# A change to a kernel

A Trainium2 kernel in raw Bass. Each change is traced through the code before it is run; then its result is given, and at the end why.

## The inputs

From the reference program:

~~~python
kernel_name = 'mk_seq_preln_d1_jaxref_r4_21e067'
~~~

The reference program's inputs, by name, type and shape:

~~~text
L0_attn_x: float32 [8, 512, 256]
L0_attn_Wq: float32 [512, 256]
L0_attn_Wk: float32 [512, 256]
L0_attn_Wv: float32 [1024, 256]
L0_attn_Wa: float32 [1024, 256]
L0_attn_ba: float32 [1024]
L0_attn_Wb: float32 [8, 256]
L0_attn_bb: float32 [8]
L0_attn_Wg: float32 [1024, 256]
L0_attn_Wo: float32 [256, 1024]
L0_attn_qc_w: float32 [512, 1, 4]
L0_attn_qc_b: float32 [512]
L0_attn_kc_w: float32 [512, 1, 4]
L0_attn_kc_b: float32 [512]
L0_attn_vc_w: float32 [1024, 1, 4]
L0_attn_vc_b: float32 [1024]
L0_attn_ln_w: float32 [128]
L0_attn_ln_b: float32 [128]
L0_ffn_wqkv: float32 [2, 256, 1536]
L0_ffn_q_scale: float32 [2, 64]
L0_ffn_k_scale: float32 [2, 64]
L0_ffn_wo: float32 [2, 512, 256]
L0_ffn_ln_g: float32 [2, 256]
L0_ffn_ln_b: float32 [2, 256]
L0_ffn_w1: float32 [2, 256, 1364]
L0_ffn_b1: float32 [2, 1364]
L0_ffn_w2: float32 [2, 682, 256]
L0_ffn_b2: float32 [2, 256]
~~~

## The kernel

This version passes the check below. Parts that the changes do not touch are left out, as marked.

~~~python
from contextlib import ExitStack
import concourse.bass as bass
from concourse import mybir
F32 = mybir.dt.float32
BF16 = mybir.dt.bfloat16
ALU = mybir.AluOpType
ACT = mybir.ActivationFunctionType
AX = mybir.AxisListType
P = 128
B, T, C = 8, 512, 256
KC = C // P
H, DK, DV, TAPS = 8, 64, 128, 4
EPS = 1e-5
WT, CT, ST = 32, 16, 4
NW, NCH, NSUB = T // WT, T // CT, CT // ST
MCH = WT // CT
NC_ = H // 2 * B
NG = NC_ // 4
TW = B * WT
# ... lines 20 to 22 left out
    def run(self, ins):
        self.k += 1
        ins.then_inc(self.sem, 1)
        self.eng.wait_ge(self.sem, self.k)
# ... lines 27 to 41 left out
        def sb(name, shape, dt=F32):
            return ctx.enter_context(nc.sbuf_tensor("n_" + name, shape, dt))
# ... lines 44 to 49 left out
        x_in = sb("x_in", [P, 2, T // P, C])
        x_t = sb("x_t", [P, 2, KC, T])
        cen = sb("cen", [P, KC, T])
        sq = sb("sq", [P, KC, T])
        std = sb("std", [P, T])
        rstd = sb("rstd", [P, T])
# ... lines 56 to 60 left out
        mean_w = sb("mean_w", [P, P])
        eps = sb("eps", [P, 1])
# ... lines 63 to 66 left out
        consts_in, consts = sem("consts_in"), sem("consts")
# ... lines 68 to 70 left out
        var_done, std_done, normed = sem("var_done"), sem("std_done"), sem("normed")
# ... lines 72 to 78 left out
        def nth(it, u, k=1, per=1):
# ... lines 80 to 197 left out
def recurrence(nc, wq, wk, wv, wa, ba, cw_qk, cb_qk, cw_v, cb_v, ident, row_mask, xn_d, beta_d, betak_d, o_d):
    HP = H // 2
    QO, GO = (0, 1, 3, 6), (None, 10, 11, 13)
# ... lines 201 to 208 left out
    with ExitStack() as ctx:
        def sb(name, shape, dt=F32):
            return ctx.enter_context(nc.sbuf_tensor("r_" + name, shape, dt))
        sems = []
        def sem(name):
# ... lines 214 to 220 stand in the diff
        b_a = sb("ba", [P, H])
# ... lines 222 to 227 left out
        raw = sb("raw", [P, SLOTS, B, TAPS - 1 + WT])
        conv = sb("conv", [P, SLOTS, B, WT])
        halo = sb("halo", [P, NCONV, B, TAPS - 1])
# ... lines 231 to 237 stand in the diff
        dec_c = sb("dec_c", [P, 2, NC_, CT + 1])
        c_exp = sb("c_exp", [P, NC_ // 4, 2, DK])
        S = sb("S", [P, NC_, DV])
        W = sb("W", [P, NC_, 2, CT])
        w_rows = sb("w_rows", [P, NG, P])
# ... lines 243 to 250 stand in the diff
        X_PS, T_PS, P_PS, M_PS = bank[0], (bank[1], bank[2]), (bank[3], bank[4]), bank[5]
        XS_PS = (X_PS, M_PS, T_PS[0], T_PS[1])
        CR_PS = (M_PS, T_PS[0], T_PS[1])
        loaded = sem("loaded")
# ... lines 255 to 260 left out
        proj_used, raw_ready, act_done, w_copied, kt_copied, gram_copied, bd_ready, c_ready = (sem(n) for n in (
# ... lines 262 to 264 left out
        xn_in = [sem("xn_in0"), sem("xn_in1")]
# ... lines 266 to 273 left out
            def n(self, per, k, back=0):
                return self.it * (2 * MCH * per) + ((self.q + 1 - back) * per + k)
# ... lines 276 to 282 left out
        with nc.Block() as block:
            @block.sync
            def _(sp):
# ... lines 286 to 300 left out
                sp.dma_start(bt[:, :, :, :].rearrange("p h c t -> p (h c t)"),
                             beta_d[0:1].rearrange("w h j b t -> w (h j b t)").to_broadcast([P, 2 * NC_ * WT]))\
                    .then_inc(bt_in, 16)
                sp.wait_ge(loaded, 11 * 16)
# ... lines 305 to 312 stand in the diff
                init((pool, prod_ready, 4), (pool, kb_ready, 1), (pool, v_ready, 1), (pool, cross_ready, 1),
# ... lines 314 to 320 stand in the diff
                     (dve, cr_used, 8), (dve, conv_done, NCONV), (dve, o_ready, 1))
# ... lines 322 to 328 stand in the diff
                     (pe, xs_done, 4), (pe, cr_done, 8), (pe, gram_done, 2), (pe, kt_done, 2))
        def pe_project(pe, at, i0, i1):
            par = at.par
            for i in range(i0, i1):
                kind, n = TILES[i]
                w_sb = {"q": w_q, "k": w_k, "v": w_v, "a": w_a}[kind]
                if i == 0:
                    pe.wait_ge(xn_in[par], (at.it + at.q // (2 * MCH)) * 16 + 16)
                pe.wait_ge(proj_used, at.w(NT, i - 1))
                for k in range(KC):
                    mm = pe.matmul(P_PS[i % 2][:, 0:TW], w_sb[:, k, n * P:(n + 1) * P], xn_w[:, par, k, :],
                                   start=(k == 0), stop=(k == KC - 1))
                mm.then_inc(proj_done, 1)
        def pe_gq(pe, at, j):
# ... lines 343 to 350 stand in the diff
            pe.wait_ge(w_ready, at.n(4, j + 1))
            for half in range(2):
                if j == 0:
                    pe.wait_ge(cr_used, at.n(8, 8))
                else:
                    pe.wait_ge(w_copied, at.n(8, 2 * (j - 1) + half + 1))
# ... lines 357 to 361 left out
        def pe_cross(pe, at, j):
            if j == 1:
                pe.wait_ge(cross_ready, at.n(1, 1))
                pe.wait_ge(xs_used, at.n(4, 1))
            else:
                pe.wait_ge(xk_used, at.n(3, j - 1))
            for g in range(NG):
                if g % 4 == 0:
                    pe.wait_ge(w_copied, at.n(8, 2 * (j - 1) + g // 4 + 1))
                mm = pe.matmul(X_PS[:, :].rearrange("p (z n) -> p z n", z=4)[:, :, g * 16:(g + 1) * 16],
                               w_rows[:, g, :],
                               cross[:, j - 1, :, :, 4 * g:4 * g + 4, :].rearrange("p k h c t -> p (k h) (c t)"),
                               start=True, stop=True)
            mm.then_inc(x_done, 1)
        def pe_state_read(pe, at, r):
# ... lines 377 to 382 left out
            else:
                pe.wait_ge(s_added, at.n(8, 8, back=1))
# ... lines 385 to 388 left out
            mm.then_inc(xs_done, 1)
# ... lines 390 to 396 stand in the diff
            else:
# ... lines 398 to 402 left out
        def pe_k_rows(pe, at, half):
# ... lines 404 to 410 stand in the diff
                                  bd_k[:, 4 * g:4 * g + 4, :, :].rearrange("p c h s -> p (c h s)"), id_sb[:, :])
            mm.then_inc(kt_done, 1)
        def pe_gram(pe, at, half, first=False):
# ... lines 414 to 420 stand in the diff
                for i in range(4):
                    g = 4 * half + i
# ... lines 423 to 426 left out
        def pe_update(pe, at, f):
            b4, half = f % 4, f // 4
            if f < 2:
                pe.wait_ge(w_copied, at.n(8, 8))
            else:
# ... lines 432 to 439 stand in the diff
            tiles = [(FIRST[4 * at.m + j], FIRST[4 * at.m + j + 1]) for j in range(4)]
# ... lines 441 to 445 left out
            for j in range(4):
                a, b_ = tiles[j]
                if j == 0:
                    a += 2
                mid = min(a + 1, b_)
# ... lines 451 to 453 left out
                if j == 3:
# ... lines 455 to 463 stand in the diff
                if f == 5:
# ... lines 465 to 492 left out
        def act_silu(act, at, i0, i1):
            par = at.par
            for i in range(i0, min(i1, NCONV)):
                kind, n = TILES[i]
                act.wait_ge(conv_done, at.w(NCONV, i + 1))
                if kind == "v":
                    dst = Vw[:, par, n % 2, n // 2 * B:(n // 2 + 1) * B, :]
                else:
                    dst = (Qw if kind == "q" else Kw)[:, par, n * B:(n + 1) * B, :]
                nc.scalar.activation(dst, conv[:, i % SLOTS, :, :], ACT.Silu).then_inc(act_done, 1)
        def act_w(act, at, j):
            for half in range(2):
                act.wait_ge(turned_w, at.n(8, 2 * j + half + 1))
                nc.scalar.activation(w_rows[:, 4 * half:4 * half + 4, :],
                                     T_PS[half][:, :].rearrange("p (g n) -> p g n", g=4), ACT.Copy)\
# ... lines 508 to 515 stand in the diff
            nc.scalar.activation(gram[:, :, 16 * half:16 * half + 16, :].rearrange("p k c t -> p k (c t)"),
                                 M_PS[:, :].rearrange("p (k n) -> p k n", k=2), ACT.Copy).then_inc(gram_copied, 1)
        def act_block_diag(act, own, at, first=False):
            par, t0 = at.par, at.t0
            act.wait_ge(kb_ready, at.w(1, 1))
            if not first:
                act.wait_ge(xs_done, at.n(4, 4, back=1))
                act.wait_ge(kt_done, at.n(2, 2, back=1))
            for hh in range(2):
                rows = slice(64 * hh, 64 * hh + 64)
# ... lines 526 to 564 left out
        def pool_products(pool, own, at, j, first=False):
# ... lines 566 to 584 left out
        def pool_cross(pool, own, at, first=False):
# ... lines 586 to 597 left out
        def pool_decays(pool, own, at, first=False):
# ... lines 599 to 799 left out
def gate_and_project(nc, wg, wo, ln_w, ln_b, w_centre, xn_d, xr_d, o_d, x2_d, xf_d):
    HG = H // 2
    with ExitStack() as ctx:
        def sb(name, shape, dt=F32):
            return ctx.enter_context(nc.sbuf_tensor("g_" + name, shape, dt))
# ... lines 805 to 808 left out
        w_g, w_o = sb("wg", [P, KC, H * DV]), sb("wo", [P, H, C])
        w_cen, mean_v, mean_c = sb("w_cen", [P, P]), sb("mean_v", [P, P]), sb("mean_c", [P, P])
        lw, lb, eps = sb("lw", [P, 1]), sb("lb", [P, 1]), sb("eps", [P, 1])
        o_in = sb("o_in", [P, 2, HG, 2 * TW])
        xn_in = sb("xn_in", [P, 2, KC, TW])
        xr_in = sb("xr_in", [P, 2, KC, TW])
        sq, std, rstd = sb("sq", [P, HG, 2 * TW]), sb("std", [P, HG, 2 * TW]), sb("rstd", [P, 2 * TW])
        dn, z, sg = sb("dn", [P, HG, 2 * TW]), sb("z", [P, 2, 2 * TW]), sb("sg", [P, 2, 2 * TW])
        og = sb("og", [P, 2, HG, 2 * TW])
        x2, xf = sb("x2", [P, 2, KC, TW]), sb("xf", [P, 2, KC, TW])
# ... lines 819 to 825 stand in the diff
        (loaded, consts, cen_done, sq_done, var_done, std_done, dn_done, gate_done, sg_done, z_done, og_done, y_done,
# ... lines 827 to 833 left out
            def n(self, per, k, back=0):
                return self.it * (2 * per) + ((self.q + 1 - back) * per + k)
# ... lines 836 to 839 left out
        def sp_front(sp, at, first=False):
# ... lines 841 to 846 left out
        def sp_back(sp, at, first=False):
# ... lines 848 to 851 left out
        def sp_store(sp, at):
            for s, src, d in ((x2_done, x2, x2_d), (xf_done, xf, xf_d)):
                sp.wait_ge(s, at.n(1, 1))
                sp.dma_start(window(d, at).rearrange("o p k b t -> (o p) (k b t)"),
                             src[:, at.u, :, :].rearrange("p k n -> p (k n)")).then_inc(stored[at.u], 16)
        def pe_centre(pe, at):
            pe.wait_ge(front_in[at.u], at.d(32))
            for g in range(HG):
                pe.wait_ge(dn_done, at.n(HG, g + 1, back=1))
# ... lines 861 to 874 stand in the diff
            pe.wait_ge(x2_done, at.n(1, 0))
            for m in range(KC):
                for n in range(H):
                    g, i = n // 2, n % 2
                    h = 2 * (2 * (g % 2) + i) + g // 2
                    pe.wait_ge(og_done, at.n(HG, g + 1))
# ... lines 881 to 883 left out
        def pe_stat(pe, at, which):
            if which == "mean":
                pe.wait_ge(x2_done, at.n(1, 1))
                pe.wait_ge(stdx_done, at.n(1, 0))
            else:
                pe.wait_ge(sqx_done, at.n(1, 1))
                pe.wait_ge(cenx_done, at.n(1, 1))
            for k in range(KC):
                mm = pe.matmul(M_PS[:, 0:TW], mean_c[:, :], x2[:, at.u, k, :] if which == "mean" else sqx[:, k, :],
                               start=(k == 0), stop=(k == KC - 1))
            mm.then_inc(mean_done if which == "mean" else varx_done, 1)
        def act_squares(act, at):
            for g in range(HG):
                act.wait_ge(cen_done, at.n(HG, g + 1))
                act.wait_ge(var_done, at.n(HG, g + 1, back=1))
                nc.scalar.activation(sq[:, g, :], C_PS[g][:, :], ACT.Square).then_inc(sq_done, 1)
# ... lines 900 to 911 stand in the diff
        def act_norm(act, at):
            act.wait_ge(cenx_done, at.n(1, 1))
            act.wait_ge(varx_done, at.n(1, 0))
            nc.scalar.activation(sqx[:, :, :], cenx[:, :, :], ACT.Square).then_inc(sqx_done, 1)
            act.wait_ge(varx_done, at.n(1, 1))
            act.wait_ge(xf_done, at.n(1, 0))
            nc.scalar.activation(stdx[:, :], M_PS[:, 0:TW], ACT.Sqrt, bias=eps[:, :]).then_inc(stdx_done, 1)
# ... lines 919 to 1036 left out
def local_layer(nc, lay, last, wqkv, wo, w1, b1, w2, b2, ln_g, ln_b, scales, tables, ident, mask, x_src, x_dst, x2_d, out):
    NT4 = T // P
    INNER, D, HPAIRS = H * 64, 64, H // 2
    HIDT = w2.shape[0] // P
    HID = HIDT * P
    def uses(names, size):
        at = {name: n for n, name in enumerate(names)}
        assert len(at) == len(names) and len(names) % size == 0
        return at, size, len(names) // size
    U = range(2)
    mm_uses = []
# ... lines 1048 to 1055 stand in the diff
    SIM = uses([(u, t, r) for u in U for t in range(NT4) for r in range(2)], 2)
    tr_uses = [(k, u, t) for u in U for t in range(NT4) for k in ("qT", "kT")]
# ... lines 1058 to 1067 left out
    TR = uses(tr_uses, 2)
    with ExitStack() as ctx:
        def sb(name, shape, dt=F32):
            return ctx.enter_context(nc.sbuf_tensor(f"f{lay}_{name}", shape, dt))
# ... lines 1072 to 1075 left out
        w_qkv, w_o = sb("wqkv", [P, KC, 3 * INNER]), sb("wo", [P, HPAIRS, C])
        w_1, w_2 = sb("w1", [P, KC, 2 * HID]), sb("w2", [P, HIDT, C])
        b_1, b_2 = sb("b1", [P, 2 * HIDT]), sb("b2", [P, KC])
        l_g, l_b, eps = sb("lg", [P, KC]), sb("lb", [P, KC]), sb("eps", [P, 1])
        id_sb, id16 = sb("id", [P, P]), sb("id16", [P, P], BF16)
        mask_sb = sb("mask", [P, 2 * P], BF16)
# ... lines 1082 to 1095 stand in the diff
        PR = sb("PR", [P, 2, 4, 2 * P])
        PT = sb("PT", [P, 2, 4, 2, P])
        nmax = sb("nmax", [P, 2, 4])
        rsum = sb("rsum", [P, 2, 2, 4])
# ... lines 1100 to 1115 stand in the diff
        x_in, x_st = [sem("x_in0"), sem("x_in1")], [sem("x_st0"), sem("x_st1")]
        mm_done, mm_free = [sem(f"mm_done{i}") for i in range(2)], [sem(f"mm_free{i}") for i in range(2)]
        sim_done, sim_free = [sem(f"sim_done{i}") for i in range(2)], [sem(f"sim_free{i}") for i in range(2)]
        tr_done, tr_free = [sem(f"tr_done{i}") for i in range(2)], [sem(f"tr_free{i}") for i in range(2)]
        class Bank:
            def __init__(self, it, table, banks, done, free, name):
                at, size, per = table
# ... lines 1123 to 1125 left out
            def claim(self, pe):
                pe.wait_ge(self.free, self.mine)
            def written(self, eng):
                eng.wait_ge(self.done, self.mine)
            def released(self, eng):
                eng.wait_ge(self.free, self.mine + 1)
        mm = lambda it, *name: Bank(it, MM, mm_ps, mm_done, mm_free, name)
        tr = lambda it, *name: Bank(it, TR, tr_ps, tr_done, tr_free, name)
        sim = lambda it, *name: Bank(it, SIM, sim_ps, sim_done, sim_free, name)
        def n(it, per, k):
            return it * per + (per + k)
        class Own:
            def __init__(self, eng, sem_):
                self.chain, self.eng = Chain(eng, sem_), eng
            def run(self, ins):
                self.chain.run(ins)
            def order(self, ins, sem_, value):
                ins.then_inc(sem_, 1)
                self.eng.wait_ge(sem_, value)
        TT, RR, FF = 2 * NT4, 4 * NT4, 2 * HIDT
        def before(u, k, step=2, per=2 * NT4):
# ... lines 1147 to 1154 stand in the diff
                for k in range(KC):
# ... lines 1156 to 1158 left out
                m.then_inc(b.done, 1)
        def pe_turn_qk(pe, it, u, t):
            pe.wait_ge(s["qk_ready"], n(it, TT, u * NT4 + t + 1))
            for kind, name in enumerate(("qT", "kT")):
# ... lines 1163 to 1166 left out
                m.then_inc(b.done, 1)
        def pe_sim(pe, it, u, t, r):
            if t == 0 and r == 0:
                tr(it, "qT", u, NT4 - 1).released(pe)
                tr(it, "kT", u, NT4 - 1).released(pe)
            b = sim(it, u, t, r)
# ... lines 1173 to 1183 stand in the diff
                    m = pe.matmul(b.ps[:, hh, i, lo:], id16[:, :], mask_sb[:, lo:], start=False, stop=True,
                                  skip_group_check=True)
            m.then_inc(b.done, 1)
# ... lines 1187 to 1222 left out
        def pe_attention(pe, it, u):
            for k in range(K + 3):
# ... lines 1225 to 1228 left out
                if 2 <= k <= K + 1:
# ... lines 1230 to 1256 stand in the diff
                for part, name in ((1, "g"), (0, "a")):
# ... lines 1258 to 1262 left out
                    m.then_inc(b.done, 1)
# ... lines 1264 to 1281 left out
        def _(sp):
            dmas = ((w_qkv[:, :, :], wqkv.rearrange("(k p) n -> p k n", p=P)), (w_o[:, :, :], wo.rearrange("(k p) n -> p k n", p=P)),
# ... lines 1284 to 1287 left out
                    (cos_t[:, :, :, :].rearrange("p t k d -> p (t k d)"), tables[:, 0:NT4 * 2 * D]),
                    (sin_t[:, :, :, :].rearrange("p t k d -> p (t k d)"), tables[:, NT4 * 2 * D:]))
# ... lines 1290 to 1320 stand in the diff
                sp.wait_ge(s["out_st"], 16 * (B + 1))
        @block.tensor
        def _(pe):
            pe.sem_inc(s["pv_half"], TT)
            pe.wait_ge(s["loaded"], 14 * 16)
            pe.wait_ge(s["consts"], 1)
            with pe.Fori(0, B // 2) as it:
# ... lines 1328 to 1332 left out
                            pe_turn_qk(pe, it, u, t - 1)
# ... lines 1334 to 1340 stand in the diff
                    for u in U:
                        pe_out(pe, it, u)
        @block.scalar
        def _(act):
            own = Own(act, s["own_act"])
            act.wait_ge(s["loaded"], 14 * 16)
            act.wait_ge(s["consts"], 1)
            act.sem_inc(s["nrm_done"], TT)
            act.sem_inc(s["exp_done"], 4 * RR)
            act.sem_inc(s["csq_done"], 2)
# ... lines 1351 to 1363 left out
            def norm(it, u, t):
                i = u * NT4 + t
                act.wait_ge(s["ssq_done"], n(it, TT, i + 1))
# ... lines 1367 to 1377 stand in the diff
                b = sim(it, u, t, r)
                lo = P * halves(t)[0]
# ... lines 1380 to 1392 left out
                act.sem_inc(b.free, 1)
# ... lines 1394 to 1400 stand in the diff
                    for t in range(NT4 + 2):
# ... lines 1402 to 1407 left out
                for u in U:
                    for k in range(K + 3):
                        if k < K:
                            exps(it, u, k)
                        if k >= 4 and k % 2 == 0:
# ... lines 1413 to 1425 stand in the diff
                                                   scale=l_g[:, k:k + 1])
                        own.run(ins) if k == 0 else ins.then_inc(s["hn_ready"], 1)
# ... lines 1428 to 1436 left out
                if last:
                    for u in U:
                        for k in range(4):
                            b = tr(it, "out", u, k)
                            b.written(act)
                            if k == 0:
                                act.wait_ge(s["out_st"], it * 32 + (u * 16 + 16))
                            nc.scalar.activation(out_sb[:, k, :], b.ps[:, 0:C], ACT.Copy).then_inc(b.free, 1)
                own.chain.restart()
        @block.gpsimd
        def _(pool):
            own = Own(pool, s["own_pool"])
            pool.memset(X[:, :, :, 0:1], 0.0)
# ... lines 1450 to 1455 stand in the diff
            for u in U:
                pool.sem_inc(x_st[u], 16)
            if last:
                pool.sem_inc(s["out_st"], 16)
            for b in range(2):
                for f in (mm_free, tr_free, sim_free):
                    pool.sem_inc(f[b], 1)
            def squares(it, u, t):
                i = u * NT4 + t
                mm(it, "q", u, t).released(pool)
# ... lines 1466 to 1477 stand in the diff
                pool.wait_ge(s["inv_done"], n(it, TT, i + 1))
# ... lines 1479 to 1486 stand in the diff
                            rotated(it, u, t)
# ... lines 1488 to 1490 left out
        def _(dve):
            own = Own(dve, s["own_dve"])
# ... lines 1493 to 1498 stand in the diff
                own.run(dve.tensor_tensor(cos_t[:, t, :, :], cos_t[:, t, :, :], sc[:, 0, :, :], ALU.mult))
                own.run(dve.tensor_tensor(sin_t[:, t, :, :], sin_t[:, t, :, :], sc[:, 1, :, :], ALU.mult))
            own.chain.restart()
            def rope(it, u, t):
# ... lines 1503 to 1506 left out
                if tb is not None:
                    tr(it, "kT", ub, tb).written(dve)
                dve.wait_ge(s["rot_used"], n(it, TT, i))
# ... lines 1510 to 1523 stand in the diff
                dve.wait_ge(s["nrm_done"], n(it, TT, i + 1))
                dve.wait_ge(s["qk_ready"], n(it, TT, i - 1))
# ... lines 1526 to 1528 left out
                own.order(dve.tensor_scalar(v[:, 0:H], v[:, 0:H], 8.0, None, ALU.mult), s["inv_done"], n(it, TT, i + 1))
# ... lines 1530 to 1564 left out
            with dve.Fori(0, B // 2) as it:
# ... lines 1566 to 1581 left out
                for u in U:
                    for m_ in range(KC):
                        b = mm(it, "wo", u, m_)
# ... lines 1585 to 1600 stand in the diff
                        b.written(dve)
                        mm(it, "g", u, i).released(dve)
                        if u and i == 0:
                            mm(it, "w2", 0, 1).written(dve)
                        ins = dve.scalar_tensor_tensor(out=hid[:, i, :], in0=b.ps[:, :], scalar=b_1[:, i:i + 1], in1=gel[:, i % 2, :],
# ... lines 1606 to 1616 left out
                        own.order(dve.tensor_tensor(xv, xv, x2[:, :, :], ALU.add), s["fin_done"], n(it, 2, u + 1))
                own.chain.restart()
def program(nc, a, out):
    dram = lambda name, shape: nc.dram_tensor(name, shape, F32, kind="Internal").ap()
# ... lines 1621 to 1625 left out
    x2_d = dram("x2_d", (NW, P, KC, B, WT))
# ... lines 1627 to 1632 left out
    for lay in range(2):
        last = lay == 1
# ... lines 1635 to 1637 left out
def kernel(**inputs):
# ... lines 1639 to 1651 left out
    D, HID, HIDP = 64, g["L0_ffn_w2"].shape[1], 768
# ... lines 1653 to 1657 left out
    both = lambda lo, hi: np.stack([np.concatenate([lo * m, hi * m], 1) for m in (scale, 1.0 / scale)], 1)
# ... lines 1659 to 1679 left out
    for lay in range(2):
# ... lines 1681 to 1685 left out
            f"w2{lay}": np.pad(w("w2"), ((0, HIDP - HID), (0, 0))), f"b2{lay}": tile_cols(w("b2"), KC),
# ... lines 1687 to 1697 left out
~~~

## The check

Each version is built for the chip and then run in the instruction-level simulator with its race detector on. The run must end, and the outputs must be finite and agree with the reference within bounds. A version can fail by a data race, a semaphore race, a deadlock, NaN or inf, wrong values, a read of memory that it has not written, or a refusal by the build. The simulator fills memory that was never written with NaN and refuses most reads of bytes that still belong to an earlier tile.

## Change 1, to the kernel above

~~~diff
--- before.py
+++ after.py
@@ -214,7 +214,7 @@
             sems.append(ctx.enter_context(nc.semaphore("r_" + name)))
             return sems[-1]
         id_sb = sb("id", [P, P])
-        ones = sb("ones", [P, P])
+        ones = sb("ones", [P, 2, P])
         rmask = sb("rmask", [P, NSUB - 1, 2, 4])
         w_q, w_k = sb("wq", [P, KC, H * DK]), sb("wk", [P, KC, H * DK])
         w_v, w_a = sb("wv", [P, KC, H * DV]), sb("wa", [P, KC, H * DV])
@@ -231,7 +231,7 @@
         prod = sb("prod", [P, 2, NC_, NPR])
         bd_qk = sb("bd_qk", [P, NC_, 2, 2, CT])
         bd_k = sb("bd_k", [P, NC_, 2, CT])
-        k_rows = sb("k_rows", [P, NG, P])
+        k_rows = sb("k_rows", [P, NG, 4, P])
         gram = sb("gram", [P, 2, NC_, CT])
         cross = sb("cross", [P, NSUB - 1, 2, 2, NC_, ST])
         dec = sb("dec", [P, 2, NC_, NSUB, ST + 1])
@@ -243,8 +243,9 @@
         Wh = sb("Wh", [P, 2, NC_, 5])
         TB = sb("TB", [P, 2, NC_, ST, ST])
         QB = sb("QB", [P, 2, NC_, ST, ST + 1])
-        xs_tmp = sb("xs_tmp", [P, 2, NC_, CT])
-        tmp = xs_tmp[:, :, :, 0:ST]
+        xs_tmp = QB[:, :, :, :, :].rearrange("p h c t s -> p (h c t s)")[:, 0:2 * NC_ * CT]\
+            .rearrange("p (h c t) -> p h c t", h=2, c=NC_)
+        tmp = sb("tmp", [P, 2, NC_, ST])[:, :, :, :]
         O = sb("O", [P, 2, NC_, WT])
         gq_ps = ctx.enter_context(nc.psum_tensor("r_gq_ps", [P, 2, NC_, NPR], F32))
         bank = [ctx.enter_context(nc.psum_tensor(f"r_bank{i}", [P, 512], F32)) for i in range(6)]
@@ -305,8 +306,9 @@
                 sp.sem_inc(o_out, 16)
             @block.gpsimd
             def _(pool):
-                for t in (S, W, k_rows):
-                    pool.memset(t[:, :, :] if t is not W else W[:, :, :, :], 0.0)
+                pool.memset(S[:, :, :], 0.0)
+                pool.memset(W[:, :, :, :], 0.0)
+                pool.memset(k_rows[:, :, :, :], 0.0)
                 pool.memset(bd_k[:, :, :, :], 0.0)
                 pool.memset(dec[:, :, :, :, :], 1.0)
                 pool.memset(dec_c[:, :, :, :], 1.0).then_inc(zeroed, 1)
@@ -314,7 +316,9 @@
                      (pool, dec_ready, 1))
             @block.vector
             def _(dve):
-                dve.memset(ones[:, :], 1.0)
+                for hh in range(2):
+                    dve.memset(ones[64 * hh:64 * hh + 64, hh, :], 1.0)
+                    dve.memset(ones[64 * (1 - hh):64 * (1 - hh) + 64, hh, :], 0.0)
                 dve.memset(halo[:, :, :, :], 0.0)
                 dve.memset(bd_qk[:, :, :, :, :], 0.0).then_inc(zeroed, 1)
                 init((dve, w_ready, 4), (dve, gq_used, 4), (dve, xk_used, 3), (dve, s_added, 8), (dve, xs_used, 4),
@@ -322,7 +326,7 @@
             @block.scalar
             def _(act):
                 init((act, proj_used, NT), (act, raw_ready, NCONV), (act, act_done, NCONV), (act, w_copied, 8),
-                     (act, kt_copied, 2), (act, gram_copied, 2), (act, bd_ready, 1), (act, c_ready, 4))
+                     (act, kt_copied, 8), (act, gram_copied, 2), (act, bd_ready, 1), (act, c_ready, 4))
             @block.tensor
             def _(pe):
                 init((pe, proj_done, NT), (pe, gq_done, 4), (pe, turned_w, 8), (pe, x_done, 3), (pe, upd_done, 8),
@@ -343,8 +347,8 @@
             pe.wait_ge(prod_ready, at.n(4, j + 1))
             pe.wait_ge(gq_used, at.n(4, j))
             for hh in range(2):
-                mm = pe.matmul(gq_ps[:, hh, :, :].rearrange("p c n -> p (c n)"), ones[64 * hh:64 * hh + 64, :],
-                               prod[64 * hh:64 * hh + 64, j % 2, :, :].rearrange("p c n -> p (c n)"),
+                mm = pe.matmul(gq_ps[:, hh, :, :].rearrange("p c n -> p (c n)"), ones[:, hh, :],
+                               prod[:, j % 2, :, :].rearrange("p c n -> p (c n)"),
                                start=True, stop=True)
             mm.then_inc(gq_done, 1)
         def pe_turn_w(pe, at, j):
@@ -390,7 +394,7 @@
         def pe_decay(pe, at, r):
             pe.wait_ge(c_ready, at.n(4, r // 2 + 1))
             if r == 0:
-                pe.wait_ge(kt_copied, at.n(2, 2, back=1))
+                pe.wait_ge(kt_copied, at.n(8, 8, back=1))
                 pe.wait_ge(xs_used, at.n(4, 2))
             elif r < 3:
                 pe.wait_ge(xs_used, at.n(4, r + 2))
@@ -404,7 +408,7 @@
             if half == 0:
                 pe.wait_ge(cr_used, at.n(8, 7))
             else:
-                pe.wait_ge(kt_copied, at.n(2, 1))
+                pe.wait_ge(kt_copied, at.n(8, 4))
             for i in range(4):
                 g = 4 * half + i
                 mm = pe.transpose(M_PS[:, i * P:(i + 1) * P],
@@ -414,7 +418,7 @@
             if half == 0:
                 pe.wait_ge(bd_ready, at.n(1, 1))
                 if not first:
-                    pe.wait_ge(kt_copied, at.n(2, 2, back=1))
+                    pe.wait_ge(kt_copied, at.n(8, 8, back=1))
             else:
                 pe.wait_ge(gram_copied, at.n(2, 1))
             for kind, src in enumerate((Kb, Qw)):
@@ -432,8 +436,7 @@
                 pe.wait_ge(s_added, at.n(8, f - 1))
             for i in range(4):
                 g = 4 * half + i
-                mm = pe.matmul(T_PS[f % 2][:, i * P:(i + 1) * P], k_rows[32 * b4:32 * b4 + 32, g, :],
-                               w_rows[32 * b4:32 * b4 + 32, g, :], start=True, stop=True)
+                mm = pe.matmul(T_PS[f % 2][:, i * P:(i + 1) * P], k_rows[:, g, b4, :], w_rows[:, g, :], start=True, stop=True)
             mm.then_inc(upd_done, 1)
         def pe_chunk(pe, at):
             nxt, nwin = at.next(), At(at.it, (at.q // MCH + 1) * MCH)
@@ -455,9 +458,9 @@
                     pe_gram(pe, nxt, 0)
                 pe_turn_w(pe, at, j)
                 if j < 3:
+                    pe_project(pe, nwin, mid, b_)
+                    pe_cross(pe, at, j + 1)
                     pe_gq(pe, at, j + 1)
-                    pe_cross(pe, at, j + 1)
-                    pe_project(pe, nwin, mid, b_)
             pe_gram(pe, nxt, 1)
             for f in range(8):
                 pe_update(pe, at, f)
@@ -508,8 +511,10 @@
                     .then_inc(w_copied, 1)
         def act_k_rows(act, at, half):
             act.wait_ge(kt_done, at.n(2, half + 1))
-            nc.scalar.activation(k_rows[:, 4 * half:4 * half + 4, :],
-                                 M_PS[:, :].rearrange("p (g n) -> p g n", g=4), ACT.Copy).then_inc(kt_copied, 1)
+            for b4 in range(4):
+                rows = slice(32 * b4, 32 * b4 + 32)
+                nc.scalar.activation(k_rows[rows, 4 * half:4 * half + 4, b4, :],
+                                     M_PS[rows, :].rearrange("p (g n) -> p g n", g=4), ACT.Copy).then_inc(kt_copied, 1)
         def act_gram(act, at, half):
             act.wait_ge(gram_done, at.n(2, half + 1))
             act.wait_ge(cross_ready, at.n(1, 0))
@@ -819,7 +824,7 @@
         cenx, sqx = sb("cenx", [P, KC, TW]), sb("sqx", [P, KC, TW])
         stdx, rstdx = sb("stdx", [P, TW]), sb("rstdx", [P, TW])
         ps = [ctx.enter_context(nc.psum_tensor(f"g_ps{i}", [P, 512], F32)) for i in range(8)]
-        C_PS, V_PS, M_PS, G_PS, Y_PS = ps[0:4], ps[4], ps[5], ps[6], ps[7]
+        C_PS, VG_PS, M_PS, Y_PS = ps[0:4], ps[4:6], ps[6], ps[7]
         names = ("loaded", "consts", "cen_done", "sq_done", "var_done", "std_done", "dn_done", "gate_done", "sg_done",
                  "z_done", "og_done", "y_done", "x2_done", "mean_done", "cenx_done", "sqx_done", "varx_done",
                  "stdx_done", "xf_done", "own_act", "own_dve")
@@ -861,14 +866,20 @@
                 pe.matmul(C_PS[g][:, :], w_cen[:, :], o_in[:, at.u, g, :], start=True, stop=True).then_inc(cen_done, 1)
         def pe_var(pe, at, g):
             pe.wait_ge(sq_done, at.n(HG, g + 1))
-            pe.wait_ge(std_done, at.n(HG, g))
-            pe.matmul(V_PS[:, :], mean_v[:, :], sq[:, g, :], start=True, stop=True).then_inc(var_done, 1)
+            if g < 2:
+                pe.wait_ge(sg_done, at.n(HG, g + 3, back=1))
+            else:
+                pe.wait_ge(std_done, at.n(HG, g - 1))
+            pe.matmul(VG_PS[g % 2][:, :], mean_v[:, :], sq[:, g, :], start=True, stop=True).then_inc(var_done, 1)
         def pe_gate(pe, at, g):
-            pe.wait_ge(sg_done, at.n(HG, g))
+            if g < 2:
+                pe.wait_ge(std_done, at.n(HG, g + 3))
+            else:
+                pe.wait_ge(sg_done, at.n(HG, g - 1))
             for i in range(2):
                 h = 2 * (2 * (g % 2) + i) + g // 2
                 for k in range(KC):
-                    mm = pe.matmul(G_PS[:, i * TW:(i + 1) * TW], w_g[:, k, h * DV:(h + 1) * DV], xn_in[:, at.u, k, :],
+                    mm = pe.matmul(VG_PS[g % 2][:, i * TW:(i + 1) * TW], w_g[:, k, h * DV:(h + 1) * DV], xn_in[:, at.u, k, :],
                                    start=(k == 0), stop=(k == KC - 1))
             mm.then_inc(gate_done, 1)
         def pe_out(pe, at):
@@ -900,12 +911,12 @@
             for g in range(HG):
                 act.wait_ge(var_done, at.n(HG, g + 1))
                 act.wait_ge(dn_done, at.n(HG, g + 1, back=1))
-                nc.scalar.activation(std[:, g, :], V_PS[:, :], ACT.Sqrt, bias=eps[:, :]).then_inc(std_done, 1)
+                nc.scalar.activation(std[:, g, :], VG_PS[g % 2][:, :], ACT.Sqrt, bias=eps[:, :]).then_inc(std_done, 1)
         def act_gates(act, at):
             for g in range(HG):
                 act.wait_ge(gate_done, at.n(HG, g + 1))
                 act.wait_ge(og_done, at.n(HG, g - 1))
-                nc.scalar.activation(sg[:, g % 2, :], G_PS[:, :], ACT.Sigmoid).then_inc(sg_done, 1)
+                nc.scalar.activation(sg[:, g % 2, :], VG_PS[g % 2][:, :], ACT.Sigmoid).then_inc(sg_done, 1)
                 act.wait_ge(dn_done, at.n(HG, g + 1))
                 nc.scalar.activation(z[:, g % 2, :], dn[:, g, :], ACT.Identity, bias=lb[:, :], scale=lw[:, :])\
                     .then_inc(z_done, 1)
@@ -1048,8 +1059,7 @@
     for u in U:
         mm_uses += [(k, u, t) for t in range(NT4) for k in ("q", "k", "v")]
     mm_uses += [("pv", u, t) for u in U for t in range(NT4)]
-    for u in U:
-        mm_uses += [("wo", u, 0), ("wo", u, 1), ("mean", u), ("var", u)]
+    mm_uses += [("wo", u, m) for u in U for m in range(2)] + [("mean", u) for u in U] + [("var", u) for u in U]
     for u in U:
         mm_uses += [(k, u, i) for i in range(HIDT) for k in ("g", "a")] + [("w2", u, 0), ("w2", u, 1)]
     MM = uses(mm_uses, 2)
@@ -1082,14 +1092,16 @@
         mean_w = sb("mean_w", [P, P])
         sc = sb("sc", [P, 2, 2, D])
         cos_t, sin_t = sb("cos", [P, NT4, 2, D]), sb("sin", [P, NT4, 2, D])
+        x_next = sb("x_next", [P, 2, KC, T])
         X = sb("X", [P, 2, KC, T + 1])
         V = sb("V", [P, 2, NT4, INNER])
-        QT = sb("QT", [P, 2, HPAIRS, T])
+        QZ = sb("QZ", [P, 2, 2, HPAIRS, T])
         KT = sb("KT", [P, 2, HPAIRS, T])
-        qk = sb("qk", [P, 2, 2, INNER])
-        sqr = sb("sqr", [P, 2 * INNER])
-        rot = sb("rot", [P, 2 * INNER])
-        qkr = sb("qkr", [P, 2, 2, INNER])
+        qk_all = sb("qk_all", [P, 4, 2, INNER])
+        qk, qkr = qk_all[:, 0:2, :, :], qk_all[:, 2:4, :, :]
+        OT = qk_all[:, :, :, :].rearrange("p a k n -> p (a k n)").rearrange("p (u h n) -> p u h n", u=2, h=HPAIRS)
+        sqr_rot = sb("sqr_rot", [P, 2, 2 * INNER])
+        sqr, rot = sqr_rot[:, 0, :], sqr_rot[:, 1, :]
         nrm = sb("nrm", [P, 2, 2 * H])
         inv = sb("inv", [P, 2, 2 * H])
         ssq = sb("ssq", [P, 2, 2 * H])
@@ -1100,16 +1112,16 @@
         rinv = sb("rinv", [P, 2, 2, 4])
         o_sb = sb("o_sb", [P, 2, INNER])
         cen = sb("cen", [P, 2, KC, T])
-        std, rstd = sb("std", [P, T]), sb("rstd", [P, T])
+        std, rstd = sb("std", [P, 2, T]), sb("rstd", [P, T])
         gel = sb("gel", [P, 2, T])
         hid = sb("hid", [P, HIDT, T])
         x2 = sb("x2", [P, KC, T]) if last else None
         out_sb = sb("out_sb", [P, NT4, C]) if last else None
-        SQ = sqr[:, :].rearrange("p (k n) -> p k n", k=KC)
+        SQ = sqr_rot[:, :, :].rearrange("p u (k n) -> p u k n", k=KC)
         mm_ps = [ctx.enter_context(nc.psum_tensor(f"f{lay}_mm{i}", [P, 512], F32)) for i in range(2)]
         tr_ps = [ctx.enter_context(nc.psum_tensor(f"f{lay}_tr{i}", [P, 512], F32)) for i in range(2)]
         sim_ps = [ctx.enter_context(nc.psum_tensor(f"f{lay}_sim{i}", [P, 2, 2, 2 * P], F32)) for i in range(2)]
-        names = ("loaded", "consts", "sq_done", "ssq_done", "nrm_done", "inv_done", "rope_done", "rot_used", "qk_ready",
+        names = ("loaded", "consts", "x_ready", "sq_done", "ssq_done", "nrm_done", "inv_done", "rope_done", "rot_used", "qk_ready",
                  "max_done", "exp_done", "pv_half", "rinv_done", "o_done", "csq_done", "cn_done", "hn_ready", "fin_done",
                  "own_act", "own_dve", "own_pool", "x2_in", "out_st")
         s = {n: sem(n) for n in names}
@@ -1147,8 +1159,7 @@
             return (u, k - step) if k >= step else (u - 1, k - step + per) if u else (u, None)
         def pe_qkv(pe, it, u, t):
             if t == 0:
-                per = 32 if lay == 0 else 16
-                pe.wait_ge(x_in[u], it * per + per)
+                pe.wait_ge(s["x_ready"], n(it, 2, u + 1))
             for kind, name in enumerate(("q", "k", "v")):
                 b = mm(it, name, u, t)
                 b.claim(pe)
@@ -1173,11 +1184,10 @@
             b.claim(pe)
             lo = P * halves(t)[0]
             for hh in range(2):
-                rows = slice(64 * hh, 64 * hh + 64)
                 for i in range(2):
                     hp = 2 * r + i
-                    pe.matmul(b.ps[:, hh, i, lo:], QT[rows, u, hp, t * P:(t + 1) * P],
-                              KT[rows, u, hp, (t - 1) * P + lo:(t + 1) * P], start=(i == 0), stop=False,
+                    pe.matmul(b.ps[:, hh, i, lo:], QZ[:, u, hh, hp, t * P:(t + 1) * P],
+                              KT[:, u, hp, (t - 1) * P + lo:(t + 1) * P], start=(i == 0), stop=False,
                               skip_group_check=True)
             for hh in range(2):
                 for i in range(2):
@@ -1230,27 +1240,27 @@
                     pe_pv(pe, it, u, k - 2)
                 if k >= 4 and k % 2 == 0:
                     pe_turn_o(pe, it, u, k // 2 - 2)
-        def pe_wo_norm(pe, it, u):
+        def pe_wo(pe, it, u):
             for m_ in range(KC):
                 b = mm(it, "wo", u, m_)
                 b.claim(pe)
                 tr(it, "oT", u, NT4 - 1).released(pe)
                 for hp in range(HPAIRS):
-                    m = pe.matmul(b.ps[:, :], w_o[:, hp, m_ * P:(m_ + 1) * P], QT[:, u, hp, :],
+                    m = pe.matmul(b.ps[:, :], w_o[:, hp, m_ * P:(m_ + 1) * P], OT[:, u, hp, :],
                                   start=(hp == 0), stop=(hp == HPAIRS - 1))
                 m.then_inc(b.done, 1)
-            for name in ("mean", "var"):
-                b = mm(it, name, u)
-                b.claim(pe)
-                if name == "mean":
-                    mm(it, "wo", u, 0).released(pe)
-                    mm(it, "wo", u, 1).released(pe)
-                else:
-                    pe.wait_ge(s["csq_done"], n(it, 2, u + 1))
-                for k in range(KC):
-                    src = X[:, u, k, 1 - k:1 - k + T] if name == "mean" else SQ[:, k, :]
-                    m = pe.matmul(b.ps[:, :], mean_w[:, :], src, start=(k == 0), stop=(k == KC - 1))
-                m.then_inc(b.done, 1)
+        def pe_stat(pe, it, name, u):
+            b = mm(it, name, u)
+            b.claim(pe)
+            if name == "mean":
+                mm(it, "wo", u, 0).released(pe)
+                mm(it, "wo", u, 1).released(pe)
+            else:
+                pe.wait_ge(s["csq_done"], n(it, 2, u + 1))
+            for k in range(KC):
+                src = X[:, u, k, 1 - k:1 - k + T] if name == "mean" else SQ[:, u, k, :]
+                m = pe.matmul(b.ps[:, :], mean_w[:, :], src, start=(k == 0), stop=(k == KC - 1))
+            m.then_inc(b.done, 1)
         def pe_mlp(pe, it, u):
             pe.wait_ge(s["hn_ready"], n(it, 2, u + 1))
             for i in range(HIDT):
@@ -1290,31 +1300,39 @@
             for dst, src in dmas:
                 sp.dma_start(dst, src).then_inc(s["loaded"], 16)
             assert len(dmas) == 14
-            with sp.Fori(0, B // 2) as it:
-                for u in U:
-                    bsl = bass.ds(it * 2 + u, 1)
-                    sp.wait_ge(x_st[u], it * 16 + 16)
-                    if lay == 0:
-                        for k in range(KC):
-                            sp.dma_start(X[:, u, k, 1:].rearrange("p (w t) -> p w t", t=WT),
-                                         x_src[0:NW, :, k, bsl, :].rearrange("w p o t -> p (w o) t")).then_inc(x_in[u], 16)
-                    else:
-                        sp.dma_start(X[:, u, :, 1:], x_src[bsl].rearrange("o p k t -> (o p) k t")).then_inc(x_in[u], 16)
-                for u in U:
-                    bsl = bass.ds(it * 2 + u, 1)
-                    if not last:
-                        mm(it, "w2", u, 0).released(sp)
-                        mm(it, "w2", u, 1).released(sp)
-                        sp.dma_start(x_dst[bsl].rearrange("o p k t -> (o p) k t"), X[:, u, :, 1:]).then_inc(x_st[u], 16)
-                    else:
-                        sp.wait_ge(s["fin_done"], n(it, 2, u))
-                        for k in range(KC):
-                            sp.dma_start(x2[:, k, :].rearrange("p (w t) -> p w t", t=WT),
-                                         x2_d[0:NW, :, k, bsl, :].rearrange("w p o t -> p (w o) t")).then_inc(s["x2_in"], 16)
-                        tr(it, "out", u, NT4 - 2).released(sp)
-                        tr(it, "out", u, NT4 - 1).released(sp)
-                        sp.dma_start(out[bsl].rearrange("o (n p) c -> p (o n) c", p=P), out_sb[:, :, :]).then_inc(s["out_st"], 16)
-                        sp.sem_inc(x_st[u], 16)
+            def load(it, u):
+                bsl = bass.ds(it * 2 + u, 1)
+                if lay == 0:
+                    for k in range(KC):
+                        sp.dma_start(x_next[:, u, k, :].rearrange("p (w t) -> p w t", t=WT),
+                                     x_src[0:NW, :, k, bsl, :].rearrange("w p o t -> p (w o) t")).then_inc(x_in[u], 16)
+                else:
+                    sp.dma_start(x_next[:, u, :, :], x_src[bsl].rearrange("o p k t -> (o p) k t")).then_inc(x_in[u], 16)
+            def store(it, u):
+                bsl = bass.ds(it * 2 + u, 1)
+                if not last:
+                    mm(it, "w2", u, 0).released(sp)
+                    mm(it, "w2", u, 1).released(sp)
+                    sp.dma_start(x_dst[bsl].rearrange("o p k t -> (o p) k t"), X[:, u, :, 1:]).then_inc(x_st[u], 16)
+                    return
+                sp.wait_ge(s["fin_done"], n(it, 2, u))
+                for k in range(KC):
+                    sp.dma_start(x2[:, k, :].rearrange("p (w t) -> p w t", t=WT),
+                                 x2_d[0:NW, :, k, bsl, :].rearrange("w p o t -> p (w o) t")).then_inc(s["x2_in"], 16)
+                tr(it, "out", u, NT4 - 2).released(sp)
+                tr(it, "out", u, NT4 - 1).released(sp)
+                sp.dma_start(out[bsl].rearrange("o (n p) c -> p (o n) c", p=P), out_sb[:, :, :]).then_inc(s["out_st"], 16)
+                sp.sem_inc(x_st[u], 16)
+            for u in U:
+                load(0, u)
+            with sp.Fori(0, B // 2 - 1) as it:
+                for u in U:
+                    sp.wait_ge(s["x_ready"], n(it, 2, u + 1))
+                    load(it + 1, u)
+                for u in U:
+                    store(it, u)
+            for u in U:
+                store(B // 2 - 1, u)
             for u in U:
                 sp.wait_ge(x_st[u], 16 * (B // 2 + 1))
             if last:
@@ -1334,7 +1352,10 @@
                 for u in U:
                     pe_attention(pe, it, u)
                 for u in U:
-                    pe_wo_norm(pe, it, u)
+                    pe_wo(pe, it, u)
+                for name in ("mean", "var"):
+                    for u in U:
+                        pe_stat(pe, it, name, u)
                 for u in U:
                     pe_mlp(pe, it, u)
                 if last:
@@ -1367,11 +1388,17 @@
                 act.wait_ge(s["inv_done"], n(it, TT, i - 1))
                 nc.scalar.activation(nrm[:, t % 2, :], ssq[:, t % 2, :], ACT.Sqrt).then_inc(s["nrm_done"], 1)
             def turned(it, u, t):
-                for dst, name in ((QT, "qT"), (KT, "kT")):
-                    b = tr(it, name, u, t)
-                    b.written(act)
-                    nc.scalar.activation(dst[:, u, :, t * P:(t + 1) * P], b.ps[:, :].rearrange("p (h n) -> p h n", h=HPAIRS),
-                                         ACT.Copy).then_inc(b.free, 1)
+                b = tr(it, "qT", u, t)
+                b.written(act)
+                for hh in range(2):
+                    rows = slice(64 * hh, 64 * hh + 64)
+                    ins = nc.scalar.activation(QZ[rows, u, hh, :, t * P:(t + 1) * P],
+                                               b.ps[rows, :].rearrange("p (h n) -> p h n", h=HPAIRS), ACT.Copy)
+                    own.run(ins) if hh == 0 else ins.then_inc(b.free, 1)
+                b = tr(it, "kT", u, t)
+                b.written(act)
+                nc.scalar.activation(KT[:, u, :, t * P:(t + 1) * P], b.ps[:, :].rearrange("p (h n) -> p h n", h=HPAIRS),
+                                     ACT.Copy).then_inc(b.free, 1)
             def exps(it, u, k):
                 t, r = k // 2, k % 2
                 idx = u * 2 * NT4 + k
@@ -1394,7 +1421,7 @@
             def o_turned(it, u, t):
                 b = tr(it, "oT", u, t)
                 b.written(act)
-                nc.scalar.activation(QT[:, u, :, t * P:(t + 1) * P], b.ps[:, :].rearrange("p (h n) -> p h n", h=HPAIRS),
+                nc.scalar.activation(OT[:, u, :, t * P:(t + 1) * P], b.ps[:, :].rearrange("p (h n) -> p h n", h=HPAIRS),
                                      ACT.Copy).then_inc(b.free, 1)
             with act.Fori(0, B // 2) as it:
                 for u in U:
@@ -1413,13 +1440,12 @@
                             o_turned(it, u, k // 2 - 2)
                 for u in U:
                     mm(it, "mean", u).released(act)
-                    if u:
-                        mm(it, "var", 0).written(act)
-                    nc.scalar.activation(SQ, cen[:, u, :, :], ACT.Square).then_inc(s["csq_done"], 1)
+                    nc.scalar.activation(SQ[:, u, :, :], cen[:, u, :, :], ACT.Square).then_inc(s["csq_done"], 1)
+                for u in U:
                     b = mm(it, "var", u)
                     b.written(act)
-                    act.wait_ge(s["cn_done"], n(it, 4, 2 * u))
-                    nc.scalar.activation(std[:, :], b.ps[:, :], ACT.Sqrt, bias=eps[:, :]).then_inc(b.free, 1)
+                    nc.scalar.activation(std[:, u, :], b.ps[:, :], ACT.Sqrt, bias=eps[:, :]).then_inc(b.free, 1)
+                for u in U:
                     act.wait_ge(s["cn_done"], n(it, 4, 2 * (u + 1)))
                     for k in range(KC):
                         ins = nc.scalar.activation(cen[:, u, k, :], cen[:, u, k, :], ACT.Identity, bias=l_b[:, k:k + 1],
@@ -1450,6 +1476,7 @@
             pool.memset(mean_w[:, :], 1.0 / C)
             pool.memset(eps[:, :], EPS).then_inc(s["consts"], 1)
             pool.wait_ge(s["consts"], 1)
+            pool.sem_inc(s["x_ready"], 2)
             pool.sem_inc(s["sq_done"], TT)
             pool.sem_inc(s["qk_ready"], TT)
             pool.sem_inc(s["rot_used"], TT)
@@ -1466,12 +1493,12 @@
                 mm(it, "k", u, t).released(pool)
                 pool.wait_ge(s["ssq_done"], n(it, TT, i))
                 q = qk[:, t % 2, :, :].rearrange("p k n -> p (k n)")
-                own.order(pool.tensor_tensor(sqr[:, :], q, q, ALU.mult), s["sq_done"], n(it, TT, i + 1))
+                own.order(pool.tensor_tensor(sqr, q, q, ALU.mult), s["sq_done"], n(it, TT, i + 1))
             def rotated(it, u, t):
                 i = u * NT4 + t
                 pool.wait_ge(s["rope_done"], n(it, TT, i + 1))
                 r = qkr[:, t % 2, :, :].rearrange("p k (h d) -> p (k h) d", d=D)
-                own.order(pool.tensor_tensor(r, r, rot[:, :].rearrange("p (h d) -> p h d", d=D), ALU.add),
+                own.order(pool.tensor_tensor(r, r, rot.rearrange("p (h d) -> p h d", d=D), ALU.add),
                            s["rot_used"], n(it, TT, i + 1))
             def normed(it, u, t):
                 i = u * NT4 + t
@@ -1479,8 +1506,17 @@
                 r = qkr[:, t % 2, :, :].rearrange("p k (h d) -> p (k h) d", d=D)
                 iv = inv[:, t % 2, :].rearrange("p (h o) -> p h o", o=1).to_broadcast([P, 2 * H, D])
                 own.order(pool.tensor_tensor(r, r, iv, ALU.mult), s["qk_ready"], n(it, TT, i + 1))
+            def take(it, u):
+                per = 32 if lay == 0 else 16
+                pool.wait_ge(x_in[u], it * per + per)
+                pool.wait_ge(x_st[u], it * 16 + 16)
+                pool.tensor_tensor(X[:, u, :, 1:], x_next[:, u, :, :], X[:, u, :, 0:1].to_broadcast([P, KC, T]), ALU.add)\
+                    .then_inc(s["x_ready"], 1)
             with pool.Fori(0, B // 2) as it:
-                for u in U:
+                take(it, 0)
+                for u in U:
+                    if u:
+                        take(it, 1)
                     for t in range(NT4 + 1):
                         if t < NT4:
                             squares(it, u, t)
@@ -1493,6 +1529,8 @@
             for name, k in (("ssq_done", TT), ("inv_done", TT), ("rope_done", TT), ("max_done", RR),
                             ("rinv_done", TT), ("o_done", TT), ("cn_done", 4), ("fin_done", 2)):
                 dve.sem_inc(s[name], k)
+            for hh in range(2):
+                own.run(dve.memset(QZ[64 * (1 - hh):64 * (1 - hh) + 64, :, hh, :, :], 0.0))
             dve.wait_ge(s["loaded"], 14 * 16)
             dve.wait_ge(s["consts"], 1)
             for t in range(NT4):
@@ -1510,14 +1548,14 @@
                 q = qk[:, t % 2, :, :].rearrange("p k (h d) -> p k h d", d=D)
                 bc = lambda tab, lo, hi: tab[:, t, :, lo:hi].rearrange("p k (o d) -> p k o d", o=1).to_broadcast([P, 2, H, hi - lo])
                 o_ = qkr[:, t % 2, :, :].rearrange("p k (h d) -> p k h d", d=D)
-                ro = rot[:, :].rearrange("p (k h d) -> p k h d", k=2, d=D)
+                ro = rot.rearrange("p (k h d) -> p k h d", k=2, d=D)
                 own.run(dve.tensor_tensor(o_, q, bc(cos_t, 0, D), ALU.mult))
                 own.run(dve.tensor_tensor(ro[:, :, :, 0:32], q[:, :, :, 32:64], bc(sin_t, 0, 32), ALU.mult))
                 own.order(dve.tensor_tensor(ro[:, :, :, 32:64], q[:, :, :, 0:32], bc(sin_t, 32, 64), ALU.mult),
                            s["rope_done"], n(it, TT, i + 1))
                 dve.wait_ge(s["sq_done"], n(it, TT, i + 1))
                 dve.wait_ge(s["nrm_done"], n(it, TT, i - 1))
-                own.order(dve.tensor_reduce(ssq[:, t % 2, :], sqr[:, :].rearrange("p (h d) -> p h d", d=D), AX.X, ALU.add),
+                own.order(dve.tensor_reduce(ssq[:, t % 2, :], sqr.rearrange("p (h d) -> p h d", d=D), AX.X, ALU.add),
                            s["ssq_done"], n(it, TT, i + 1))
             def inverse(it, u, t):
                 i = u * NT4 + t
@@ -1585,16 +1623,18 @@
                         b.written(dve)
                         xv = X[:, u, m_, 1:]
                         own.order(dve.tensor_tensor(xv, b.ps[:, :], xv, ALU.add), b.free, b.mine + 1)
+                for u in U:
                     b = mm(it, "mean", u)
                     b.written(dve)
                     for k in range(KC):
                         ins = dve.tensor_tensor(cen[:, u, k, :], X[:, u, k, 1 - k:1 - k + T], b.ps[:, :], ALU.subtract)
                         own.run(ins) if k == 0 else own.order(ins, b.free, b.mine + 1)
+                for u in U:
                     mm(it, "var", u).released(dve)
-                    own.run(dve.reciprocal(rstd[:, :], std[:, :]))
+                    own.run(dve.reciprocal(rstd[:, :], std[:, u, :]))
                     for k in range(KC):
                         own.order(dve.tensor_tensor(cen[:, u, k, :], cen[:, u, k, :], rstd[:, :], ALU.mult),
-                                   s["cn_done"], n(it, 4, 2 * u + k + 1))
+                                  s["cn_done"], n(it, 4, 2 * u + k + 1))
                 for u in U:
                     for i in range(HIDT):
                         b = mm(it, "a", u, i)
~~~

### Trace

1. The hunks, in order.
   - Recurrence: `ones` becomes [P,2,P]. `k_rows` becomes [P,NG,4,P]. `xs_tmp` becomes a view of `QB`, and `tmp` gets its own storage.
   - Recurrence init: the memsets follow the new shapes, and `kt_copied` starts at 8.
   - Recurrence PE: `pe_gq` and `pe_update` contract over 128 rows, the `kt_copied` waits are rescaled, and `pe_chunk` runs project, cross, gq. On ACT, `act_k_rows` makes four copies.
   - Gate: V and G share two banks `VG_PS`, with new waits on `std_done` and `sg_done`.
   - Local layer data: a new `mm_uses` order. New buffers `x_next`, `QZ`, `qk_all` (with views `qk`, `qkr`, `OT`), `sqr_rot` (views `sqr`, `rot`, `SQ`) and `std` [P,2,T], plus the semaphore `x_ready`.
   - Local layer code: `pe_wo`/`pe_stat`, the SP `load`/`store` split, pool `take`, ACT `turned` and norm, and DVE order.

2. `k_rows`. ACT writes partitions 32*b4..+31 of block b4, and pool zeroes the rest before the init barrier. `pe_update` then multiplies block b4 by all of `w_rows`. Are all 128 rows of `w_rows` defined? `act_w` copies whole `T_PS` rows, and `w_copied` at n(8,8) precedes f=0, so rows outside the quadrant contribute exactly 0.

3. `kt_copied`: four increments per half, eight per chunk, initial 8. For q=0, half 1 of `pe_k_rows` waits n(8,4)=12, which is 8+4. The next chunk's gram waits n(8,8,back=1)=16 at q=1, which is 8+8, before overwriting `M_PS` and before the updates that read `k_rows`. `pe_decay` uses the same form. The last of the four copies on the in-order ACT queue gives the full count. The printed lines hold no old-scale wait.

4. `ones`: for hh=0, rows 0..63 are 1 and rows 64..127 are 0, and hh=1 is the mirror. All four memsets precede the `zeroed` increment on DVE. `prod` spans both halves and `prod_ready` covers it, so the sum is unchanged.

5. `xs_tmp` over `QB`: `QB` has 2*32*4*5=1280 elements and `xs_tmp` takes 1024, so the view fits. Whether a live `QB` value overlaps `xs_tmp` depends on lines 599 to 799, which are left out. This stays open as a risk only.

6. `pe_chunk`: can project or cross starve gq? At j=0, cross(1) needs `cross_ready`, `xs_used` and `w_copied` n(8,1), n(8,2), which come from `pe_turn_w(0)` just before it. Cross never waits on gq(1) directly. Project waits `proj_used` of tile i-2, freed by ACT. The ACT and DVE call order is left out, so no cycle is shown.

7. Gate banks: 4+2+1+1=8. Bank 0 carries var 0, var 2, gate 0, gate 2. Var 2 waits std 1, gate 0 waits std 3 (var 2 read), gate 2 waits sg 1, and next var 0 waits sg 3 with back=1. Bank 1 follows with counts one higher. Each reuse waits for the last reader of its bank. The waits need all four vars issued before gate 0. An interleaved var(0), gate(0) would deadlock, since gate 0 needs the std of var 2. The calling lines are left out. No printed line interleaves them.

8. Local space, last layer, in bytes per partition. Weights 12288+4096+12288+6144=34816. Biases, gains, eps 76. `id_sb`, `id16`, mask, `mean_w` 1792. `sc` and tables 5120. Subtotal 41804. `x_next` 8192, `X` 8208, `V` 16384, `QZ` 32768, `KT` 16384, `qk_all` 16384, `sqr_rot` 8192 bring 148316. `nrm`/`inv`/`ssq` 384, `PR` 8192, `PT` 8192, small statistics 160, `o_sb` 4096, `cen` 8192, `std`+`rstd` 6144, `gel` 4096, `hid` 12288 bring 200060. `x2` and `out_sb` bring 208252. The Trainium skill's SBUF page leaves about 208 KiB, or 212992, so about 4.7 KB remain, enough for ordinary padding of these tensors.

9. `QZ`: who writes the zero halves before PE reads? DVE memsets rows 64*(1-hh) and waits through `own.run` before any rope. `pe_sim` follows the release of the qT turn, which needs `qk_ready`, which needs `rope_done` from DVE. So the zeros precede the first read. ACT fills the other half. The first copy is waited on, and the second releases the bank. `start=(i == 0)` still clears one bank per hh, and i=1 writes other columns.

10. `OT` over `qk_all`: u=0 covers `qk`, u=1 covers `qkr`. `o_turned(it, 0, 0)` follows an oT transpose in attention. The printed PE loop has both attentions after the qkv section, where `pe_turn_qk` waits `qk_ready` for each tile. The last such value (8 tiles) implies squares, rope, rotated and normed have finished. The PE reads of `qkr` also finish earlier, because the Trainium skill's tensor page says matmuls complete in order. In the next trip `squares` waits for release of the new q and k banks, whose matmuls follow `pe_wo` on PE. The evacuation line itself is left out.

11. `SQ`: u=0 is `sqr` and u=1 is `rot`. Their pool and DVE uses end before attention. ACT waits `var` written, so PE has finished with `SQ` before the next trip.

12. Statistic banks: wo00, wo01, wo10, wo11, mean0, mean1, var0, var1 alternate 0,1, matching PE order. var0 claims bank 0 after DVE frees mean0, and also waits `csq_done`. ACT squares both u before waiting for var0; DVE frees both means before waiting for the var release. No cycle results. `std[:, u]` is rewritten only after the same ACT stream waited `cn_done` for that u in the previous trip.

13. Input path. `x_ready` starts at 2. In trip 0 `take` makes it 3 and 4, and SP waits 3 and 4 before loading batch it+1 into `x_next`. Layer 0 `x_in[u]` is 32, 64, 96, 128 for trips 0 to 3, and `take` waits it*32+32. A later load cannot fill an earlier wait, since it follows `x_ready`. `x_st[u]` starts at 16; trip 1 waits 32 from `store(0, u)`. The middle trip 2 waits 48 and trip 3 waits 64. SP makes three loop trips, then stores batch 3, giving 80 = 16*(4+1).

14. Does SP block itself? At trip it, x_ready for u=1 needs `store(it-1, 1)`, issued in the previous SP trip, and pool's u=0 work, which needs PE on data already ready. It closes. In the last layer `x_st` rises after the `out` releases, so PE has finished reading `X`.

15. `take` operands are SBUF, legal for GpSimd. Column 0 is zeroed by pool before its `consts` wait, each core reads its own partitions, and x+0 keeps the value. The written range starts at column 1, so it does not overlap the broadcast read.

16. Weighing. No printed line gives a fault. The riskiest visible access is `OT` overwriting `qk`/`qkr`, closed by `pe.wait_ge(s["qk_ready"], n(it, TT, u * NT4 + t + 1))` ahead of attention. The residual risks are the unseen gate issue order (hang), the unseen PE/ACT order around `pe_chunk` (hang), and `QB` lifetime (wrong values). The forecast is that the version passes.

Verdict before the run: it passes the check (chance of passing: 77 in 100).

### Result

The version passed the check.

## Why change 1 passed

A near version failed with a data race:

~~~text
RaceCondition: Serialization hazard (Pool instruction with Q7 core 4 writing SBUF partitions 64-79 then Pool instruction with Q7 core 0 writing SBUF partitions 64-79): the earlier instruction is Pool instruction #1810 and engine Pool is only synchronized with Pool instructions through #1809 when the current instruction issues; two Q7 cores both reading, or both writing, the same 16 SBUF partitions at the same time can corrupt data and hang the Pool engine (seen on trn2 hardware). Make the Pool engine wait for the earlier instruction's completion before it issues the current one.
Earlier instruction:
I-7800 :  PL Memset out=[dt.float32@f0_X_set:[[2052, 128], [513, 4]]] mode=Const constant=0 
[cut]
~~~

From that version to this one:

~~~diff
--- before.py
+++ after.py
@@ -1474,6 +1474,4 @@
             own = Own(pool, s["own_pool"])
             pool.memset(X[:, :, :, 0:1], 0.0)
-            for hh in range(2):
-                pool.memset(QZ[64 * (1 - hh):64 * (1 - hh) + 64, :, hh, :, :], 0.0)
             pool.memset(mean_w[:, :], 1.0 / C)
             pool.memset(eps[:, :], EPS).then_inc(s["consts"], 1)
@@ -1532,4 +1530,6 @@
                             ("rinv_done", TT), ("o_done", TT), ("cn_done", 4), ("fin_done", 2)):
                 dve.sem_inc(s[name], k)
+            for hh in range(2):
+                own.run(dve.memset(QZ[64 * (1 - hh):64 * (1 - hh) + 64, :, hh, :, :], 0.0))
             dve.wait_ge(s["loaded"], 14 * 16)
             dve.wait_ge(s["consts"], 1)
~~~

The weak place is zeroing the unused halves of `QZ`, a buffer this change adds. The `hh=0` memset starts at partition 64.

In the near version it sat on Pool directly after `pool.memset(X[:, :, :, 0:1], 0.0)`, with no wait between. The message names that `X` memset (`f0_X_set`) as the earlier instruction, with core 4 writing 64-79, and a following Pool instruction whose core 0 writes 64-79. The second instruction is cut off, but of the Pool memsets printed after `X` only the `hh=0` memset of `QZ` starts at partition 64, so only its core 0 writes 64-79.

The deciding rule comes from the message: Pool cores count from the operand's start partition, and two cores may not both write the same 16 partitions at once. The skill's GPSIMD page adds that consecutive Pool instructions are no barrier between cores. Different buffers do not help, since the hazard is about partitions.

This version uses `own.run(dve.memset(QZ[64 * (1 - hh)...` on Vector, each memset waited on. The Pool memsets left there, `X`, `mean_w` and `eps`, all start at partition 0, so each core keeps its own partitions. The kernel before the change had no `QZ`.

The zeros reach PE in time: they precede `rope` on DVE, `rope_done` leads to `qk_ready`, and `pe_turn_qk` waits on that before `pe_sim` reads `QZ`.

The trace in hindsight. The forecast was right. Step 9 decided it: it named the DVE memsets, `own.run` and the path to the first read. It never asked what start partition 64 would mean on Pool; step 15 touched the core map only for `take`.

Step 7 is false: "The waits need all four vars issued before gate 0". Gate 0 waits `std_done` at `at.n(HG, g + 3)`, the third std, so three vars (0, 1, 2) suffice; var 3 is needed by gate 1.

The other numbers recount correctly, including 208252 bytes against about 208 KiB. Steps 5, 6, 7 and 10 rested on left-out lines. The pass settles for the simulator that the gate issue order and the `pe_chunk` order do not hang, and that the `QB` and `qk_all` aliases do no harm there; the chip was not run.

To carry over. When a change adds memsets over partition halves, check which engine runs them: back-to-back Pool instructions whose operands start at different partitions need a wait on completion where two different cores would write the same 16 partitions, even when they write different buffers.
